# Layer-3 and transposed-score PSUM storage moved from the two pA banks to pB, with the tensor engine's per-group order and waits rearranged

A Trainium2 kernel in raw Bass, reviewed for correctness before it was run.

## The reference

~~~python
import numpy as np
import jax
import jax.numpy as jnp
def _softmax(x, axis=-1):
    return jax.nn.softmax(x, axis=axis)
def _gelu(x):
    return jax.nn.gelu(x, approximate=True)
def _silu(x):
    return jax.nn.silu(x)
def _sigmoid(x):
    return jax.nn.sigmoid(x)
def _layernorm(x, axis=-1, eps=1e-05):
    m = jnp.mean(x, axis=axis, keepdims=True)
    v = jnp.var(x, axis=axis, keepdims=True)
    return (x - m) / jnp.sqrt(v + eps)
def _scatter_add(tgt, idx, src, axis=0):
    return tgt.at[idx].add(src)
def _segment_sum(src, seg, n):
    return jax.ops.segment_sum(src, seg, n)
kernel_name = 'mk_rec_standalone_d1_rec_r8_ede5ce'
def setup_inputs(seed: int=0):
    np.random.seed(seed)
    _w = jnp.asarray
    def _rec_inputs():
        import jax
        import jax.numpy as jnp
        _rk = jax.random.key(seed)
        r_mask = jax.random.randint(jax.random.fold_in(_rk, 1), (512, 200), 0, 2, jnp.int32)
        return r_mask
    r_mask = _rec_inputs()
    def _L0_rec_setup():
        import jax, jax.numpy as jnp
        import numpy as np
        B, S, D = (512, 200, 64)
        POS_DIM = 2
        H1, H2 = (80, 40)
        NEG_INF = -1000000000.0
        key = jax.random.key(seed)
        ks = jax.random.split(key, 12)
        scale = lambda fan_in: 1.0 / np.sqrt(fan_in)
        return {'sequence_emb': jax.random.normal(ks[0], (B, S, D), dtype=jnp.float32), 'target_emb': jax.random.normal(ks[1], (B, D), dtype=jnp.float32), 'mask': jax.random.randint(ks[2], (B, S), 0, 2, dtype=jnp.int32), 'pos_emb': jax.random.normal(ks[3], (S, POS_DIM), dtype=jnp.float32) * 0.02, 'proj_w': jax.random.normal(ks[4], (D + POS_DIM, D), dtype=jnp.float32) * scale(D + POS_DIM), 'proj_b': jnp.zeros((D,), dtype=jnp.float32), 'w1': jax.random.normal(ks[5], (4 * D, H1), dtype=jnp.float32) * scale(4 * D), 'b1': jnp.zeros((H1,), dtype=jnp.float32), 'w2': jax.random.normal(ks[6], (H1, H2), dtype=jnp.float32) * scale(H1), 'b2': jnp.zeros((H2,), dtype=jnp.float32), 'w3': jax.random.normal(ks[7], (H2, 1), dtype=jnp.float32) * scale(H2), 'b3': jnp.zeros((1,), dtype=jnp.float32)}
    _L0_rec_all = _L0_rec_setup()
    _L0_rec_in = {k: v for k, v in _L0_rec_all.items() if k in ('sequence_emb', 'target_emb', 'pos_emb', 'proj_w', 'proj_b', 'w1', 'b1', 'w2', 'b2', 'w3', 'b3')}
    del _L0_rec_all
    return {'r_mask': r_mask, 'L0_rec_sequence_emb': _L0_rec_in['sequence_emb'], 'L0_rec_target_emb': _L0_rec_in['target_emb'], 'L0_rec_pos_emb': _L0_rec_in['pos_emb'], 'L0_rec_proj_w': _L0_rec_in['proj_w'], 'L0_rec_proj_b': _L0_rec_in['proj_b'], 'L0_rec_w1': _L0_rec_in['w1'], 'L0_rec_b1': _L0_rec_in['b1'], 'L0_rec_w2': _L0_rec_in['w2'], 'L0_rec_b2': _L0_rec_in['b2'], 'L0_rec_w3': _L0_rec_in['w3'], 'L0_rec_b3': _L0_rec_in['b3']}
def reference(r_mask, L0_rec_sequence_emb, L0_rec_target_emb, L0_rec_pos_emb, L0_rec_proj_w, L0_rec_proj_b, L0_rec_w1, L0_rec_b1, L0_rec_w2, L0_rec_b2, L0_rec_w3, L0_rec_b3):
    import jax
    import jax.numpy as jnp
    def _L0_rec_ref(sequence_emb, target_emb, mask, pos_emb, proj_w, proj_b, w1, b1, w2, b2, w3, b3):
        import jax, jax.numpy as jnp
        import numpy as np
        B, S, D = (512, 200, 64)
        POS_DIM = 2
        H1, H2 = (80, 40)
        NEG_INF = -1000000000.0
        tgt = jnp.broadcast_to(target_emb[:, None, :], (B, S, D))
        pos = jnp.broadcast_to(pos_emb[None, :, :], (B, S, POS_DIM))
        tgt = jnp.concatenate([tgt, pos], axis=-1) @ proj_w + proj_b
        din = jnp.concatenate([tgt, sequence_emb, tgt - sequence_emb, tgt * sequence_emb], axis=-1)
        h = jax.nn.sigmoid(din @ w1 + b1)
        h = jax.nn.sigmoid(h @ w2 + b2)
        score = (h @ w3 + b3)[..., 0]
        score = jnp.where(mask == 0, jnp.float32(NEG_INF), score)
        attn = jax.nn.softmax(score, axis=-1)
        return jnp.einsum('bs,bsd->bd', attn, sequence_emb)
    y = _L0_rec_ref(L0_rec_sequence_emb, L0_rec_target_emb, r_mask, L0_rec_pos_emb, L0_rec_proj_w, L0_rec_proj_b, L0_rec_w1, L0_rec_b1, L0_rec_w2, L0_rec_b2, L0_rec_w3, L0_rec_b3)
    return y
_drawn_inputs = setup_inputs
def setup_inputs(seed=0):
    import zlib
    import numpy as np
    out = dict(_drawn_inputs(seed))
    spreads = {'L0_rec_proj_b': (0.0, 2.0), 'L0_rec_b1': (0.0, 2.0), 'L0_rec_b2': (0.0, 2.0)}
    factors = {'L0_rec_pos_emb': 64.0}
    for name, (base, spread) in spreads.items():
        noise = np.random.default_rng([zlib.crc32(name.encode()), seed]).standard_normal(out[name].shape)
        drawn = base * np.exp(spread * noise) if base else spread * noise
        out[name] = jnp.asarray(drawn.astype(out[name].dtype))
    for name, factor in factors.items():
        out[name] = (out[name] * factor).astype(out[name].dtype)
    return out
~~~

## The kernel before

This version passed the check below.

~~~python
import concourse.bass as bass
from concourse import mybir
from contextlib import ExitStack
def din_attention_program(nc, r_mask, seq, target, pos_emb, proj_w, proj_b, w1, b1, w2, b2, w3, b3, out):
    fp32 = mybir.dt.float32
    i32 = mybir.dt.int32
    ALU = mybir.AluOpType
    ACT = mybir.ActivationFunctionType
    AX = mybir.AxisListType
    B, S, D = seq.shape
    H1, H2 = w2.shape
    POS = pos_emb.shape[1]
    P = 128
    Q = B // P
    NP = S // 2
    NQ = S // 4
    NGRP = S // 8
    BLK = 16
    NBLK = -(-S // BLK)
    TILE = 32
    NT = P // TILE
    PPT = BLK // 2 // NT
    SQ = B // TILE
    HALF = 64
    HB = H1 - HALF
    NEG_INF = -1000000000.0
    LOWEST = -3.0e38
    NX, NZA, NZB, NG, RING, SQRING = 8, 4, 2, 12, 2, 4
    def steps_of(c):
        return min(BLK, S - c * BLK)
    def pairs_of(c):
        return steps_of(c) // 2
    def last_pair(c):
        return (c * BLK + steps_of(c)) // 2 - 1
    def block_of_last_group(g):
        c = g * 8 // BLK
        return c if 0 <= g < NGRP and 4 * g + 3 == last_pair(c) else None
    L2_LAG, L3_LAG, ST_LAG = 1, 2, 3
    END = NGRP + ST_LAG
    seq_v = seq.rearrange("(q p) s d -> p q s d", p=P)
    seq_sq = seq.rearrange("(r k) (m i) (h d) -> i h r k m d", r=TILE, i=2, h=2)
    mask_v = r_mask.rearrange("(q p) s -> p q s", p=P)
    tgt_v = target.rearrange("(q p) d -> p q d", p=P)
    out_v = out.rearrange("(q p) d -> p q d", p=P)
    ctx = ExitStack()
    with ctx:
        ctx.enter_context(nc.allow_non_contiguous_dma(reason="squares of 32 features, small vectors, the position table"))
        def sb(name, shape, dt=fp32):
            return ctx.enter_context(nc.sbuf_tensor(name, shape, dt))
        def ps(name, n=512):
            return ctx.enter_context(nc.psum_tensor(name, [P, n], fp32))
        def sem(name):
            return ctx.enter_context(nc.semaphore(name))
        seq_sb = [sb(f"seq_sb{r}", [P, Q, BLK, D]) for r in range(RING)]
        squares = [sb(f"squares{r}", [P, SQ, 4, TILE]) for r in range(SQRING)]
        mask_i = sb("mask_i", [P, Q, S], i32)
        tgt_sb = sb("tgt_sb", [P, Q, D])
        pos_t = sb("pos_t", [POS, S])
        proj_t2 = sb("proj_t2", [D, 2, D])
        proj_p2 = sb("proj_p2", [POS, 2, D])
        proj_b2 = sb("proj_b2", [P, 1])
        w1_sb = sb("w1_sb", [P, 4, H1])
        w1a, w1b, w1c, w1d = (w1_sb[:, n, :] for n in range(4))
        b1_a = sb("b1_a", [1, 2, HALF])
        b1_b = sb("b1_b", [1, 8, HB])
        w2_raw = sb("w2_raw", [H1, H2])
        w2_two = sb("w2_two", [P, H2])
        b2_2 = sb("b2_2", [P, 1])
        w3_2 = sb("w3_2", [P, 1])
        b3_sb = sb("b3_sb", [P, 1])
        ident = sb("ident", [P, P])
        ones = sb("ones", [P, 1])
        first_act = sb("first_act", [P, 1])
        w_seq = sb("w_seq", [P, H1])
        wB = sb("wB", [P, 3, 2, HB])
        w_tgt2 = sb("w_tgt2", [P, P])
        tgt_t = sb("tgt_t", [D, 512])
        T2 = sb("T2", [P, 512])
        P_t = sb("P_t", [D, S])
        P_pair = sb("P_pair", [P, NP])
        UA = sb("UA", [P, 512])
        UB = sb("UB", [P, 512])
        b1_2 = sb("b1_2", [P, 2])
        VA = sb("VA", [P, S])
        VB = sb("VB", [P, NGRP])
        w2s = sb("w2s", [H1, 2, HALF])
        w2A = sb("w2A", [P, HALF])
        w2B = sb("w2B", [P, 2, HALF])
        repeat = sb("repeat", [H1, 8, HB])
        parity = sb("parity", [P, 2, 1])
        w3s = sb("w3s", [P, PPT, TILE])
        bias2 = sb("bias2", [P, 1])
        bias3 = sb("bias3", [P, 1])
        X1 = [sb(f"X1_{r}", [P, 4, 512]) for r in range(NX // 4)]
        X2 = [sb(f"X2_{r}", [P, 512]) for r in range(NX)]
        HidA = [sb(f"HidA{r}", [P, 2, 512]) for r in range(NZA)]
        HidB = [sb(f"HidB{r}", [P, 512]) for r in range(NZB)]
        G = [sb(f"G{r}", [P, 512]) for r in range(NG)]
        rows = sb("rows", [P, 512])
        masked = [sb(f"masked{r}", [P, Q, BLK + 1]) for r in range(2)]
        shifted = [sb(f"shifted{r}", [P, Q, BLK + 1]) for r in range(2)]
        E = [sb(f"E{r}", [P, Q, BLK + 1]) for r in range(2)]
        mix = sb("mix", [P, Q, BLK, D + 1])
        acc = sb("acc", [P, Q, D + 1])
        inv = sb("inv", [P, Q, 1])
        result = sb("result", [P, Q, D])
        pA = ps("pA", 1024)
        pL3, pST = pA[:, 0:512], pA[:, 512:1024]
        pB = ps("pB")
        pT = ps("pT")
        pL2 = [ps(f"pL2{i}") for i in range(4)]
        s_seq = [sem(f"seq_loaded{r}") for r in range(RING)]
        s_sq = [sem(f"squares_loaded{r}") for r in range(SQRING)]
        s_tgt = sem("target_loaded")
        s_proj = sem("projection_loaded")
        s_w1 = sem("w1_loaded")
        s_small = sem("first_biases_loaded")
        s_w2 = sem("w2_loaded")
        s_late = sem("w3_and_biases_loaded")
        s_mask = sem("mask_loaded")
        s_zero = sem("columns_cleared")
        s_set = sem("gpsimd_setup")
        s_pset = sem("tensor_setup")
        s_vset = sem("vector_setup")
        s_aset = sem("scalar_setup")
        s_x1 = sem("quad_transposed")
        s_x2 = sem("products_written")
        s_l1a = sem("layer1_first_units_done")
        s_l1b = sem("layer1_last_units_done")
        s_za = sem("targets_added_first_units")
        s_zb = sem("targets_added_last_units")
        s_ha = sem("hidden1_first_units_done")
        s_hb = sem("hidden1_last_units_done")
        s_l2 = sem("layer2_done")
        s_g = sem("hidden2_done")
        s_l3 = sem("layer3_done")
        s_rows = sem("rows_copied")
        s_st = sem("scores_transposed")
        s_fill = sem("scores_preset")
        s_soft = sem("softmax_step")
        s_exp = sem("exp_done")
        s_mix = sem("block_read")
        s_tree = sem("sum_step")
        s_sum = sem("block_summed")
        s_fin = sem("final_step")
        s_out = sem("output_stored")
        SOFT = 4
        TGT_T, P_SET, W_SET, B1_SET, V_SET, W2_SET, W3_SET, U_SET, BIAS_SET = range(1, 10)
        TGT_TR, P_MM, T_MM, B1_MM, V_MM, U_MM, W2_MM, SUM_MM = range(1, 9)
        N_PROJ, N_W1, N_SMALL, N_W2, N_LATE = 3, 2, 4, 3, 5
        block = ctx.enter_context(nc.Block())
        def load_squares(queue, g, j):
            i, h = divmod(j, 2)
            queue.dma_start(squares[g % SQRING][j * TILE:(j + 1) * TILE, :, :, :],
                            seq_sq[i, h, :, :, 4 * g:4 * g + 4, :]).then_inc(s_sq[g % SQRING], 16)
        @block.sync
        def _(sp):
            sp.dma_start(tgt_sb[:, :, :], tgt_v).then_inc(s_tgt, 16)
            sp.dma_start(proj_t2[:, :, :], proj_w[0:D, :].unsqueeze(1).to_broadcast([D, 2, D])).then_inc(s_proj, 16)
            for j in range(2):
                load_squares(sp, 0, j)
            sp.dma_start(w1_sb[0:D, :, :], w1.rearrange("(n d) h -> d n h", d=D)).then_inc(s_w1, 16)
            for h in range(2):
                sp.dma_start(proj_b2[h * D:(h + 1) * D, :], proj_b.rearrange("(d a) -> d a", a=1))\
                  .then_inc(s_small, 16)
            for j in range(4):
                load_squares(sp, 1, j)
            sp.wait_ge(s_zero, 1)
            for h in range(2):
                sp.dma_start(b2_2[h * HALF:h * HALF + H2, :], b2.rearrange("(h a) -> h a", a=1)).then_inc(s_late, 16)
                sp.dma_start(w3_2[h * HALF:h * HALF + H2, :], w3).then_inc(s_late, 16)
            sp.dma_start(b3_sb[:, :], b3.rearrange("(a b) -> a b", a=1).to_broadcast([P, 1])).then_inc(s_late, 16)
            for g in range(2, NGRP):
                if g >= SQRING:
                    sp.wait_ge(s_x1, 2 * (g - SQRING) + 2)
                for j in range(4):
                    load_squares(sp, g, j)
                if g == 2:
                    sp.dma_start(mask_i[:, :, :], mask_v).then_inc(s_mask, 16)
                if g % 2 == 1:
                    c = (g - 3) // 2
                    if c >= RING:
                        sp.wait_ge(s_mix, c - RING + 1)
                    sp.dma_start(seq_sb[c % RING][:, :, :, :], seq_v[:, :, c * BLK:(c + 1) * BLK, :])\
                      .then_inc(s_seq[c % RING], 16)
            for c in range((NGRP - 4) // 2 + 1, NBLK):
                sp.wait_ge(s_mix, c - RING + 1)
                n = steps_of(c)
                sp.dma_start(seq_sb[c % RING][:, :, 0:n, :], seq_v[:, :, c * BLK:c * BLK + n, :])\
                  .then_inc(s_seq[c % RING], 16)
            sp.wait_ge(s_fin, 2)
            sp.dma_start(out_v, result[:, :, :]).then_inc(s_out, 16)
            sp.wait_ge(s_out, 16)
        @block.scalar
        def _(act):
            act.dma_start(proj_p2[:, :, :], proj_w[D:D + POS, :].unsqueeze(1).to_broadcast([POS, 2, D]))\
               .then_inc(s_proj, 16)
            act.dma_start(pos_t[:, :], pos_emb.rearrange("s j -> j s")).then_inc(s_proj, 16)
            for j in range(2, 4):
                load_squares(act, 0, j)
            act.dma_start(w1_sb[D:2 * D, :, :], w1.rearrange("(n d) h -> d n h", d=D)).then_inc(s_w1, 16)
            b1_row = b1.rearrange("(a h) -> a h", a=1)
            act.dma_start(b1_a[:, :, :], b1_row[:, 0:HALF].unsqueeze(1).to_broadcast([1, 2, HALF])).then_inc(s_small, 16)
            act.dma_start(b1_b[:, :, :], b1_row[:, HALF:H1].unsqueeze(1).to_broadcast([1, 8, HB])).then_inc(s_small, 16)
            act.wait_ge(s_set, 1)
            nc.scalar.activation(first_act[:, :], ones[:, :], ACT.Tanh)
            act.wait_ge(s_pset, T_MM)
            nc.scalar.activation(T2[:, :], pT[:, :], ACT.Copy).then_inc(s_aset, 1)
            act.dma_start(w2_raw[:, :], w2).then_inc(s_w2, 16)
            for h in range(2):
                act.dma_start(w2_two[h * HALF:(h + 1) * HALF, :], w2[0:HALF, :]).then_inc(s_w2, 16)
            def first_units(u):
                act.wait_ge(s_za, u + 1)
                for i in range(2):
                    h = HidA[u % NZA][:, i, :]
                    last = nc.scalar.activation(h, h, ACT.Tanh, scale=0.5, bias=VA[:, 4 * u + i:4 * u + i + 1])
                last.then_inc(s_ha, 1)
            def second_layer(p):
                act.wait_ge(s_l2, p // 4 + 1)
                if p >= NG:
                    act.wait_ge(s_l3, (p - NG) * 2 // BLK + 1)
                if p == 0:
                    act.wait_ge(s_vset, BIAS_SET)
                nc.scalar.activation(G[p % NG][:, :], pL2[p % 4][:, :], ACT.Tanh, scale=0.5, bias=bias2[:, 0:1])\
                  .then_inc(s_g, 1)
            for n in range(END):
                g = n - L2_LAG
                if 0 <= g < NGRP:
                    act.wait_ge(s_zb, g + 1)
                    nc.scalar.activation(HidB[g % NZB][:, :], HidB[g % NZB][:, :], ACT.Tanh, scale=0.5,
                                         bias=VB[:, g:g + 1]).then_inc(s_hb, 1)
                if n < NGRP:
                    first_units(2 * n)
                if 0 <= g < NGRP:
                    for j in range(4):
                        second_layer(4 * g + j)
                c = block_of_last_group(n - L3_LAG)
                if c is not None:
                    act.wait_ge(s_l3, c + 1)
                    if c > 0:
                        act.wait_ge(s_st, c)
                    nc.scalar.activation(rows[:, :].rearrange("p (r k) -> p r k", k=SQ), pL3.rearrange("p (k r) -> p r k", r=TILE), ACT.Identity, bias=bias3[:, 0:1]).then_inc(s_rows, 1)
                if n < NGRP:
                    first_units(2 * n + 1)
                c = block_of_last_group(n - ST_LAG)
                if c is not None:
                    act.wait_ge(s_soft, SOFT * c + 3)
                    if c >= 2:
                        act.wait_ge(s_sum, c - 1)
                    w = steps_of(c) + 1
                    nc.scalar.activation(E[c % 2][:, :, 0:w], shifted[c % 2][:, :, 0:w], ACT.Exp).then_inc(s_exp, 1)
        @block.tensor
        def _(pe):
            pe.wait_ge(s_tgt, 16)
            pe.wait_ge(s_set, 2)
            for q in range(Q):
                last = nc.tensor.transpose(pA[0:D, q * P:(q + 1) * P], tgt_sb[:, q, :], ident[:, :])
            last.then_inc(s_pset, 1)
            pe.wait_ge(s_proj, 16 * N_PROJ)
            nc.tensor.matmul(pL2[0][:, 0:S], proj_p2[:, :, :].rearrange("k a m -> k (a m)"), pos_t[:, :],
                             start=True, stop=True).then_inc(s_pset, 1)
            pe.wait_ge(s_vset, TGT_T)
            nc.tensor.matmul(pT[:, :], proj_t2[:, :, :].rearrange("k a m -> k (a m)"), tgt_t[:, :],
                             start=True, stop=True).then_inc(s_pset, 1)
            pe.wait_ge(s_small, 16 * N_SMALL)
            nc.tensor.matmul(pL2[3][:, 0:1], b1_a[:, :, :].rearrange("k a m -> k (a m)"), ones[0:1, :],
                             start=True, stop=True)
            nc.tensor.matmul(pL2[3][:, 1:2], b1_b[:, :, :].rearrange("k a m -> k (a m)"), ones[0:1, :],
                             start=True, stop=True).then_inc(s_pset, 1)
            def wB_2d(n):
                return wB[:, n, :, :].rearrange("k a m -> k (a m)")
            def setup_biases():
                pe.wait_ge(s_vset, W_SET)
                nc.tensor.matmul(pL2[1][:, 0:S], w_tgt2[0:D, :], P_t[:, :], start=True, stop=True)
                for j in range(4):
                    last = nc.tensor.matmul(pL2[2][32 * j:32 * j + 32, 0:NGRP], wB_2d(2), P_pair[:, j:NP:4],
                                            start=True, stop=True)
                last.then_inc(s_pset, 1)
            def setup_targets():
                pe.wait_ge(s_aset, 1)
                nc.tensor.matmul(pL2[0][:, :], w_tgt2[0:D, :], T2[0:D, :], start=True, stop=True)
                nc.tensor.matmul(pB[:, :], w_tgt2[D:2 * D, :], T2[D:2 * D, :], start=True, stop=True)\
                  .then_inc(s_pset, 1)
            def setup_layer2():
                pe.wait_ge(s_vset, V_SET)
                pe.wait_ge(s_set, 3)
                pe.wait_ge(s_w2, 16 * N_W2)
                nc.tensor.matmul(pL2[2][:, 0:H2], repeat[HALF:H1, :, :].rearrange("k a m -> k (a m)"),
                                 w2_raw[HALF:H1, :], start=True, stop=True).then_inc(s_pset, 1)
                pe.wait_ge(s_vset, W3_SET)
                nc.tensor.matmul(pL2[1][:, 0:1], w2s[:, :, :].rearrange("k a m -> k (a m)"), ones[0:H1, :],
                                 start=True, stop=True)
                nc.tensor.matmul(pL2[1][:, 8:9], w3s[0:H2, 0, 0:1].to_broadcast([H2, P]), ones[0:H2, :],
                                 start=True, stop=True).then_inc(s_pset, 1)
            def x1(p):
                return X1[p // 4 % 2][:, p % 4, :]
            def x2(p):
                return X2[p % NX][:, :]
            def layer1_first(u):
                pe.wait_ge(s_x2, 2 * u + 2)
                if u >= 1:
                    pe.wait_ge(s_za, u)
                for w, x in ((w_seq[:, 0:HALF], x1), (w1_sb[:, 3, 0:HALF], x2)):
                    for k in range(2):
                        for i in range(2):
                            half = slice(i * D, (i + 1) * D)
                            last = nc.tensor.matmul(pA[k * HALF:(k + 1) * HALF, i * 512:(i + 1) * 512], w[half, :],
                                                    x(2 * u + k)[half, :], start=(x is x1), stop=(x is x2))
                last.then_inc(s_l1a, 1)
            def layer1_last(g):
                if g >= 1:
                    pe.wait_ge(s_zb, g)
                for n, x in ((0, x1), (1, x2)):
                    for j in range(4):
                        last = nc.tensor.matmul(pB[32 * j:32 * j + 32, :], wB_2d(n), x(4 * g + j),
                                                start=(n == 0), stop=(n == 1))
                last.then_inc(s_l1b, 1)
            def layer2_first(g):
                if g >= 1:
                    pe.wait_ge(s_g, 4 * g)
                else:
                    pe.wait_ge(s_vset, BIAS_SET)
                for k in range(2):
                    u = 2 * g + k
                    pe.wait_ge(s_ha, u + 1)
                    for i in range(2):
                        for r in range(2):
                            half = slice(r * HALF, (r + 1) * HALF)
                            nc.tensor.matmul(pL2[2 * k + r][i * HALF:(i + 1) * HALF, :], w2A[half, :],
                                             HidA[u % NZA][half, i, :], start=True, stop=False)
            def layer2_last(g):
                pe.wait_ge(s_hb, g + 1)
                for j in range(4):
                    quarter = slice(32 * j, 32 * j + 32)
                    last = nc.tensor.matmul(pL2[j][:, :], w2B[quarter, :, :].rearrange("k a m -> k (a m)"),
                                            HidB[g % NZB][quarter, :], start=False, stop=True)
                last.then_inc(s_l2, 1)
            def layer3(c, quads):
                pe.wait_ge(s_za, quads)
                if c > 0:
                    pe.wait_ge(s_rows, c)
                pe.wait_ge(s_g, last_pair(c) + 1)
                per = pairs_of(c) // NT
                for k in range(per):
                    for j in range(NT):
                        p = c * BLK // 2 + j * per + k
                        last = nc.tensor.matmul(pL3[j * TILE:(j + 1) * TILE, :], w3s[:, k, :], G[p % NG][:, :],
                                                start=(k == 0), stop=(k == per - 1))
                last.then_inc(s_l3, 1)
            def transpose_scores(c, quads):
                pe.wait_ge(s_za, quads)
                if c > 0:
                    pe.wait_ge(s_soft, SOFT * c)
                pe.wait_ge(s_rows, c + 1)
                for q in range(Q):
                    last = nc.tensor.transpose(pST[:, q * P:(q + 1) * P], rows[:, q * P:(q + 1) * P], ident[:, :])
                last.then_inc(s_st, 1)
            setup_biases()
            setup_targets()
            pe.wait_ge(s_vset, U_SET)
            for n in range(END):
                if n < NGRP:
                    c = block_of_last_group(n - 1 - L3_LAG)
                    if c is not None:
                        pe.wait_ge(s_rows, c + 1)
                    c = block_of_last_group(n - 1 - ST_LAG)
                    if c is not None:
                        pe.wait_ge(s_soft, SOFT * (c + 1))
                    layer1_first(2 * n)
                g = n - L2_LAG
                if 0 <= g < NGRP:
                    layer2_first(g)
                if n < NGRP:
                    layer1_first(2 * n + 1)
                if n == 0:
                    setup_layer2()
                if 0 <= g < NGRP:
                    layer2_last(g)
                c = block_of_last_group(n - ST_LAG)
                if c is not None:
                    transpose_scores(c, min(2 * n + 2, NQ))
                c = block_of_last_group(n - L3_LAG)
                if c is not None:
                    layer3(c, min(2 * n + 2, NQ))
                if n < NGRP:
                    layer1_last(n)
        @block.gpsimd
        def _(pool):
            nc.gpsimd.memset(ones[:, :], 1.0)
            nc.gpsimd.memset(ident[:, :], 0.0).then_inc(s_set, 1)
            pool.wait_ge(s_set, 1)
            nc.gpsimd.affine_select(out=ident[:, :], in_=ident[:, :], compare_op=ALU.not_equal, fill=1.0, base=0,
                                    pattern=[[-1, P]], channel_multiplier=1).then_inc(s_set, 1)
            pool.wait_ge(s_set, 2)
            nc.gpsimd.tensor_copy(repeat[HALF:H1, :, :], ident[HALF:H1, HALF:H1].unsqueeze(1).to_broadcast([HB, 8, HB]))\
              .then_inc(s_set, 1)
            pool.wait_ge(s_set, 3)
            for r in range(2):
                nc.gpsimd.memset(masked[r][:, :, 1:BLK + 1], NEG_INF).then_inc(s_fill, 1)
            nc.gpsimd.memset(acc[:, :, :], 0.0).then_inc(s_tree, 1)
            steps = 1
            for c in range(NBLK):
                n = steps_of(c)
                e = E[c % 2]
                pool.wait_ge(s_exp, c + 1)
                pool.wait_ge(s_seq[c % RING], 16 * (c // RING + 1))
                if c == 0:
                    pool.wait_ge(s_tree, steps)
                else:
                    pool.wait_ge(s_sum, c)
                if c + 2 < NBLK:
                    nc.gpsimd.memset(masked[c % 2][:, :, 1:BLK + 1], NEG_INF).then_inc(s_fill, 1)
                nc.gpsimd.tensor_tensor(mix[:, :, 0:n, 0:D], seq_sb[c % RING][:, :, 0:n, :],
                                        e[:, :, 1:n + 1].unsqueeze(3).to_broadcast([P, Q, n, D]), ALU.mult)\
                  .then_inc(s_mix, 1)
                nc.gpsimd.tensor_copy(mix[:, :, 0:n, D], e[:, :, 1:n + 1]).then_inc(s_tree, 1)
                nc.gpsimd.tensor_tensor(acc[:, :, :], acc[:, :, :], e[:, :, 0:1].to_broadcast([P, Q, D + 1]), ALU.mult)\
                  .then_inc(s_tree, 1)
                steps += 2
                pool.wait_ge(s_mix, c + 1)
                while n > 1:
                    n //= 2
                    pool.wait_ge(s_tree, steps)
                    nc.gpsimd.tensor_tensor(mix[:, :, 0:n, :], mix[:, :, 0:n, :], mix[:, :, n:2 * n, :], ALU.add)\
                      .then_inc(s_tree, 1)
                    steps += 1
                pool.wait_ge(s_tree, steps)
                nc.gpsimd.tensor_tensor(acc[:, :, :], acc[:, :, :], mix[:, :, 0, :], ALU.add).then_inc(s_sum, 1)
        @block.vector
        def _(dve):
            nc.vector.memset(b2_2[:, :], 0.0)
            nc.vector.memset(w3_2[:, :], 0.0).then_inc(s_zero, 1)
            nc.vector.memset(wB[:, :, :, :], 0.0).then_inc(s_zero, 1)
            nc.vector.memset(w2s[:, :, :], 0.0)
            nc.vector.memset(w2A[:, :], 0.0)
            nc.vector.memset(w2B[:, :, :], 0.0)
            nc.vector.memset(w3s[:, :, :], 0.0)
            nc.vector.memset(masked[0][:, :, 0:1], LOWEST)
            def transpose_quad(u):
                g, k = divmod(u, 2)
                dve.wait_ge(s_sq[g % SQRING], 64 * (g // SQRING + 1))
                if g >= 2:
                    dve.wait_ge(s_l1b, g - 1)
                nc.vector.transpose(X1[g % 2][:, 2 * k:2 * k + 2, :],
                                    squares[g % SQRING][:, :, 2 * k:2 * k + 2, :].rearrange("p k m d -> p m k d"))\
                  .then_inc(s_x1, 1)
            def products(u):
                dve.wait_ge(s_x1, u + 1)
                for p in (2 * u, 2 * u + 1):
                    if p >= NX:
                        dve.wait_ge(s_l1b, (p - NX) // 4 + 1)
                    nc.vector.scalar_tensor_tensor(out=X2[p % NX][:, :], in0=pT[:, :], scalar=P_pair[:, p:p + 1],
                                                   in1=X1[p // 4 % 2][:, p % 4, :], op0=ALU.add, op1=ALU.mult)\
                      .then_inc(s_x2, 1)
            dve.wait_ge(s_pset, TGT_TR)
            nc.vector.tensor_copy(tgt_t[:, :].rearrange("d (k r) -> d k r", r=TILE),
                                  pA[0:D, 0:512].rearrange("d (r k) -> d k r", k=SQ)).then_inc(s_vset, 1)
            dve.wait_ge(s_pset, P_MM)
            dve.wait_ge(s_small, 16 * N_SMALL)
            nc.vector.tensor_scalar(P_t[:, :], pL2[0][0:D, 0:S], proj_b2[0:D, 0:1], None, ALU.add)
            for h in range(2):
                half = slice(h * D, (h + 1) * D)
                last = nc.vector.tensor_scalar(P_pair[half, :], pL2[0][half, h:S:2], proj_b2[half, 0:1], None, ALU.add)
            last.then_inc(s_vset, 1)
            dve.wait_ge(s_w1, 16 * N_W1)
            for h, n, h0, h1 in ((0, 2, 0, HALF), (1, 8, HALF, H1)):
                half = slice(h * D, (h + 1) * D)
                nc.vector.tensor_tensor(w_tgt2[half, :].rearrange("p (n h) -> p n h", n=n),
                                        w1_sb[half, 0, h0:h1].unsqueeze(1).to_broadcast([D, n, h1 - h0]),
                                        w1_sb[half, 2, h0:h1].unsqueeze(1).to_broadcast([D, n, h1 - h0]), ALU.add)
            nc.vector.tensor_tensor(w_seq[:, :], w1b, w1c, ALU.subtract)
            dve.wait_ge(s_zero, 2)
            for h in range(2):
                half = slice(h * D, (h + 1) * D)
                nc.vector.tensor_tensor(wB[half, 0, h, :], w1_sb[half, 1, HALF:H1], w1_sb[half, 2, HALF:H1],
                                        ALU.subtract)
                nc.vector.tensor_copy(wB[half, 1, h, :], w1_sb[half, 3, HALF:H1])
                last = nc.vector.tensor_tensor(wB[half, 2, h, :], w1_sb[half, 0, HALF:H1], w1_sb[half, 2, HALF:H1],
                                               ALU.add)
            last.then_inc(s_vset, 1)
            transpose_quad(0)
            dve.wait_ge(s_vset, W_SET)
            dve.wait_ge(s_aset, 1)
            products(0)
            dve.wait_ge(s_pset, B1_MM)
            nc.vector.tensor_copy(b1_2[:, :], pL2[3][:, 0:2]).then_inc(s_vset, 1)
            dve.wait_ge(s_vset, B1_SET)
            dve.wait_ge(s_pset, V_MM)
            for h in range(2):
                half = slice(h * HALF, (h + 1) * HALF)
                nc.vector.tensor_scalar(VA[half, 0:S - 2 * h], pL2[1][half, 2 * h:S], b1_2[half, 0:1], 0.5,
                                        ALU.add, ALU.mult)
            nc.vector.tensor_scalar(VB[:, :], pL2[2][:, 0:NGRP], b1_2[:, 1:2], 0.5, ALU.add, ALU.mult).then_inc(s_vset, 1)
            dve.wait_ge(s_w2, 16 * N_W2)
            nc.vector.tensor_scalar(w2A[:, 0:H2], w2_two[:, :], 0.5, None, ALU.mult)
            for i in range(2):
                last = nc.vector.tensor_scalar(w2s[:, i, 0:H2], w2_raw[:, :], 0.5, None, ALU.mult)
            last.then_inc(s_vset, 1)
            dve.wait_ge(s_late, 16 * N_LATE)
            flat = w3s[:, :, :].rearrange("p k c -> p (k c)")
            for i in range(2):
                half = slice(i * HALF, i * HALF + H2)
                last = nc.vector.tensor_scalar(flat[half, i::TILE + 2],
                                               w3_2[half, :].to_broadcast([H2, PPT]), 0.5, None, ALU.mult)
            last.then_inc(s_vset, 1)
            dve.wait_ge(s_pset, U_MM)
            nc.vector.tensor_copy(UA[:, :], pL2[0][:, :])
            nc.vector.tensor_copy(UB[:, :], pB[:, :]).then_inc(s_vset, 1)
            transpose_quad(1)
            products(1)
            def layer2_weights():
                dve.wait_ge(s_set, 2)
                nc.vector.tensor_reduce(parity[:, :, :], ident[:, :].rearrange("p (j i h) -> p i j h", j=4, i=2), AX.XY,
                                        ALU.add).then_inc(s_zero, 1)
                dve.wait_ge(s_zero, 3)
                dve.wait_ge(s_pset, W2_MM)
                for i in range(2):
                    nc.vector.tensor_scalar(w2B[:, i, 0:H2], pL2[2][:, 0:H2], parity[:, i, :], 0.5, ALU.mult, ALU.mult)
                dve.wait_ge(s_pset, SUM_MM)
                nc.vector.tensor_scalar(bias2[:, :], pL2[1][:, 0:1], b2_2[:, 0:1], 0.5, ALU.add, ALU.mult)
                nc.vector.tensor_tensor(bias3[:, :], pL2[1][:, 8:9], b3_sb[:, :], ALU.add).then_inc(s_vset, 1)
            new_max = pST.rearrange("p (q x) -> p q x", q=Q)[:, :, TILE - 1:TILE]
            def softmax_step(c):
                n = steps_of(c)
                x = n // NT
                scores = pST.rearrange("p (q j x) -> p q j x", q=Q, j=NT)[:, :, :, 0:x]
                dve.wait_ge(s_st, c + 1)
                dve.wait_ge(s_fill, c + 1)
                if c == 0:
                    dve.wait_ge(s_mask, 16)
                nc.vector.copy_predicated(
                    masked[c % 2][:, :, 1:n + 1].rearrange("p q (j x) -> p q j x", j=NT),
                    mask_i[:, :, c * BLK:c * BLK + n].rearrange("p q (j x) -> p q j x", j=NT),
                    scores).then_inc(s_soft, 1)
                dve.wait_ge(s_soft, SOFT * c + 1)
                nc.vector.tensor_reduce(new_max, masked[c % 2][:, :, 0:n + 1], AX.X, ALU.max).then_inc(s_soft, 1)
                dve.wait_ge(s_soft, SOFT * c + 2)
                if c >= 2:
                    dve.wait_ge(s_exp, c - 1)
                nc.vector.tensor_tensor(shifted[c % 2][:, :, 0:n + 1], masked[c % 2][:, :, 0:n + 1],
                                        new_max.to_broadcast([P, Q, n + 1]), ALU.subtract).then_inc(s_soft, 1)
                nc.vector.tensor_copy(masked[(c + 1) % 2][:, :, 0:1], new_max).then_inc(s_soft, 1)
            def targets_first(u):
                dve.wait_ge(s_l1a, u + 1)
                if u >= NZA:
                    dve.wait_ge(s_l2, (u - NZA) // 2 + 1)
                nc.vector.tensor_tensor(HidA[u % NZA][:, :, :], pA[:, :].rearrange("p (i b) -> p i b", i=2),
                                        UA[:, :].unsqueeze(1).to_broadcast([P, 2, 512]), ALU.add).then_inc(s_za, 1)
            def targets_last(g):
                dve.wait_ge(s_l1b, g + 1)
                if g >= NZB:
                    dve.wait_ge(s_l2, g - NZB + 1)
                nc.vector.tensor_tensor(HidB[g % NZB][:, :], pB[:, :], UB[:, :], ALU.add).then_inc(s_zb, 1)
            dve.wait_ge(s_vset, U_SET)
            for n in range(END):
                if 0 <= n - 1 < NGRP:
                    targets_last(n - 1)
                if n + 1 < NGRP:
                    transpose_quad(2 * n + 2)
                if n < NGRP:
                    targets_first(2 * n)
                if n + 1 < NGRP:
                    products(2 * n + 2)
                    transpose_quad(2 * n + 3)
                if n < NGRP:
                    targets_first(2 * n + 1)
                if n == 0:
                    layer2_weights()
                c = block_of_last_group(n - ST_LAG)
                if c is not None:
                    softmax_step(c)
                if n + 1 < NGRP:
                    products(2 * n + 3)
            dve.wait_ge(s_sum, NBLK)
            nc.vector.reciprocal(inv[:, :, :], acc[:, :, D:D + 1]).then_inc(s_fin, 1)
            dve.wait_ge(s_fin, 1)
            nc.vector.tensor_tensor(result[:, :, :], acc[:, :, 0:D], inv[:, :, :].to_broadcast([P, Q, D]), ALU.mult)\
              .then_inc(s_fin, 1)
_INS = ['r_mask', 'L0_rec_sequence_emb', 'L0_rec_target_emb', 'L0_rec_pos_emb', 'L0_rec_proj_w', 'L0_rec_proj_b',
        'L0_rec_w1', 'L0_rec_b1', 'L0_rec_w2', 'L0_rec_b2', 'L0_rec_w3', 'L0_rec_b3']
def kernel(**inputs):
    import numpy as _np
    import concourse.bacc as _bacc
    from concourse import mybir as _mybir
    from concourse.bass_utils import run_bass_kernel_spmd as _run
    nc = _bacc.Bacc("TRN2", target_bir_lowering=False, num_devices=1)
    arrays, args = {}, []
    for name in _INS:
        a = _np.ascontiguousarray(inputs[name])
        arrays[f"in_{name}"] = a
        args.append(nc.dram_tensor(f"in_{name}", a.shape, _mybir.dt.from_np(a.dtype), kind="ExternalInput").ap())
    b, _, d = inputs['L0_rec_sequence_emb'].shape
    out = nc.dram_tensor("out_dram", (b, d), _mybir.dt.float32, kind="ExternalOutput").ap()
    din_attention_program(nc, *args, out)
    r = _run(nc, [arrays], core_ids=[0])
    return r.results[0]["out_dram"]
~~~

## The change

The third layer's scores and their transposes used to borrow the two banks of `pA`, so the first-layer matmuls of the next group had to wait for the score copy and the softmax. The change puts both in `pB`, which is idle between `targets_last` and the next `layer1_last`. Transposes and layer 3 move to just after the first `layer1_first` of a step. The waits for the copied rows and the softmax move down to just before `layer1_last`, so the first-unit matmuls run without that stall.

~~~diff
--- before.py
+++ after.py
@@ -104,10 +104,10 @@
         acc = sb("acc", [P, Q, D + 1])
         inv = sb("inv", [P, Q, 1])
         result = sb("result", [P, Q, D])
         pA = ps("pA", 1024)
-        pL3, pST = pA[:, 0:512], pA[:, 512:1024]
         pB = ps("pB")
+        pL3, pST = pB[:, :], pB[:, :]
         pT = ps("pT")
         pL2 = [ps(f"pL2{i}") for i in range(4)]
         s_seq = [sem(f"seq_loaded{r}") for r in range(RING)]
         s_sq = [sem(f"squares_loaded{r}") for r in range(SQRING)]
@@ -334,10 +334,10 @@
                     quarter = slice(32 * j, 32 * j + 32)
                     last = nc.tensor.matmul(pL2[j][:, :], w2B[quarter, :, :].rearrange("k a m -> k (a m)"),
                                             HidB[g % NZB][quarter, :], start=False, stop=True)
                 last.then_inc(s_l2, 1)
-            def layer3(c, quads):
-                pe.wait_ge(s_za, quads)
+            def layer3(c, groups):
+                pe.wait_ge(s_zb, groups)
                 if c > 0:
                     pe.wait_ge(s_rows, c)
                 pe.wait_ge(s_g, last_pair(c) + 1)
                 per = pairs_of(c) // NT
@@ -346,10 +346,10 @@
                         p = c * BLK // 2 + j * per + k
                         last = nc.tensor.matmul(pL3[j * TILE:(j + 1) * TILE, :], w3s[:, k, :], G[p % NG][:, :],
                                                 start=(k == 0), stop=(k == per - 1))
                 last.then_inc(s_l3, 1)
-            def transpose_scores(c, quads):
-                pe.wait_ge(s_za, quads)
+            def transpose_scores(c, groups):
+                pe.wait_ge(s_zb, groups)
                 if c > 0:
                     pe.wait_ge(s_soft, SOFT * c)
                 pe.wait_ge(s_rows, c + 1)
                 for q in range(Q):
@@ -359,15 +359,15 @@
             setup_targets()
             pe.wait_ge(s_vset, U_SET)
             for n in range(END):
                 if n < NGRP:
-                    c = block_of_last_group(n - 1 - L3_LAG)
-                    if c is not None:
-                        pe.wait_ge(s_rows, c + 1)
-                    c = block_of_last_group(n - 1 - ST_LAG)
-                    if c is not None:
-                        pe.wait_ge(s_soft, SOFT * (c + 1))
                     layer1_first(2 * n)
+                c = block_of_last_group(n - ST_LAG)
+                if c is not None:
+                    transpose_scores(c, min(n, NGRP))
+                c = block_of_last_group(n - L3_LAG)
+                if c is not None:
+                    layer3(c, min(n, NGRP))
                 g = n - L2_LAG
                 if 0 <= g < NGRP:
                     layer2_first(g)
                 if n < NGRP:
@@ -375,15 +375,15 @@
                 if n == 0:
                     setup_layer2()
                 if 0 <= g < NGRP:
                     layer2_last(g)
-                c = block_of_last_group(n - ST_LAG)
-                if c is not None:
-                    transpose_scores(c, min(2 * n + 2, NQ))
-                c = block_of_last_group(n - L3_LAG)
-                if c is not None:
-                    layer3(c, min(2 * n + 2, NQ))
-                if n < NGRP:
+                if n < NGRP:
+                    c = block_of_last_group(n - L3_LAG)
+                    if c is not None:
+                        pe.wait_ge(s_rows, c + 1)
+                    c = block_of_last_group(n - ST_LAG)
+                    if c is not None:
+                        pe.wait_ge(s_soft, SOFT * (c + 1))
                     layer1_last(n)
         @block.gpsimd
         def _(pool):
             nc.gpsimd.memset(ones[:, :], 1.0)
~~~

## The check

The check is the build for the chip, then a run in the instruction-level simulator with its race detector on. The run must end, and the outputs must be finite and agree with the reference within bounds. The ways it can end:

A. it passes
B. a data race: two accesses to the same memory (SBUF, PSUM or DRAM) that nothing orders, a PSUM bank conflict among them
C. a semaphore race: a wait that different increments can meet, or an increment or clear that is not ordered with a wait and can change what the wait sees
D. deadlock or hang: instructions wait on each other for ever, whether the build finds the cycle, the simulator stops, or the run times out
E. NaN or inf turns up in an output or on the way
F. wrong values: finite, but they differ from the reference by more than the check allows
G. a read of memory that was never written or still holds another tile's data, or an access out of bounds
H. the build refuses the kernel: no space, an operand or instruction that the hardware rules do not allow, or a check of the builder such as low-precision accumulation
I. the chip stops the program with an error

## The review, before the run

**Schedule.** `block_of_last_group(g)` returns a block for g = 1, 3, …, 23 (c = 0..11) and for g = 24 (c = 12, the short block: 8 steps, last pair 99). With `L3_LAG` = 2 and `ST_LAG` = 3, `layer3` runs at n = 3, 5, …, 25 and 26. `transpose_scores` runs at n = 4, 6, …, 26 and 27. Up to n = 25 the two alternate. At n = 26 both run: transpose of block 11, then layer 3 of block 12.

**pB, n < 25.** Writers are `layer1_last`, `layer3`, `transpose_scores` and DVE's `new_max`. Readers are `targets_last`, ACT's rows copy and `softmax_step`.
- Odd n: `layer3(c, n)` waits `s_zb >= n`, so `targets_last(n-1)` has finished reading. `layer1_last(n)` then waits `s_rows >= c + 1`, so ACT has read the scores.
- Even n: `transpose_scores(c, n)` has the same `s_zb` wait. `layer1_last(n)` waits `s_soft >= SOFT * (c + 1)`, which covers all four softmax instructions, including both later reads of `new_max`.
- The next odd step's `layer3` inherits that softmax wait from PE order.

These steps are safe.

**pB, the tail (least trust).** From n = 25 the `if n < NGRP` block holding the `s_rows` and `s_soft` waits no longer runs.
- n = 25: `layer3(11, 25)` waits `s_zb >= 25`. The softmax of block 10 was waited for at n = 24. Safe.
- n = 26: `transpose_scores(11, 25)` waits `s_soft >= 44` and `s_rows >= 12`, then fills pB and raises `s_st` to 12.
- PE goes straight on to `layer3(12, 25)`. Its waits are `s_zb >= 25`, `s_rows >= 12` and `s_g >= 100`.
- All three are already met. ACT issues second-layer pairs 96..99 before the rows copy of block 11, and PE has just waited for that copy.
- Nothing sits between the two calls.

So four `start=True` matmuls overwrite all 128 partitions × 512 columns of pB. Meanwhile DVE, released by the same `s_st`, runs `copy_predicated` from `pST`. It then writes `new_max` into pB and reads it twice. Nothing makes PE wait for `s_soft >= 48` before `layer3(12)`; that wait comes only in `transpose_scores(12)` at n = 27.

ACT's rows copy of block 12 waits only `s_l3 >= 13` and `s_st >= 12`. Its read of pB is therefore also unordered with DVE's `new_max` writes. The Trainium skill's PSUM page also makes two engines on one bank and quadrant a collision, even at different addresses.

The earlier version ran the same pair at n = 26, but `pL3` and `pST` were different banks of `pA`.

**Deadlock.**
- n = 3: `layer3(0)` needs `s_zb` 3 (first thing in DVE n = 3, from `layer1_last(2)`) and `s_g` 8 (ACT n = 2).
- n = 4: `transpose_scores(0)` needs `s_zb` 4. `layer1_last(4)` needs `s_soft` 4. DVE's softmax needs `s_l1a` 10, and `layer1_first(9)` precedes `layer1_last(4)` on PE.
- `second_layer` waits on `s_l3`, which now rises earlier.
- `min(n, NGRP)` gives 25 at the end, and `targets_last(24)` at n = 25 supplies it.

No cycle found.

**Other points.**
- `pA` is now used only by the first-layer units after setup. `s_za >= u` orders `layer1_first` against `targets_first`.
- Setup's use of `pB` ends before `U_SET`, which PE waits for.
- PSUM is 2 + 1 + 1 + 4 = 8 banks, unchanged.
- Accumulation groups in pB each close before the next opens in the same quadrant; the four row strips are separate quadrants.
- Semaphore increments are unchanged, each with one producing engine or the same DMA ring as before.
- Shapes and access patterns of `pL3` and `pST` are still [128, 512]. Numerics are unchanged.

If the detector missed it, block 11's scores would be overwritten and the values would be wrong.

A 3%, B 91%, C 1%, D 1%, E 1%, F 2%, G 0.5%, H 0.3%, I 0.2%.

Forecast: B

## The result

The version failed with a data race.

~~~text
PsumBankConflict: PSUM bank conflict (core 0): DVE READ(pB) and the earlier PE WRITE(pB) both use PSUM bank 2, partitions 0-31, and nothing orders them: the earlier instruction is PE instruction #1063 and engine DVE is only synchronized with PE instructions through #1062. Two engines may not access one 2048-byte PSUM bank within the same 32-partition quadrant at the same time, reads included and whether or not their bytes overlap (here partitions 0-31 on PE and 0-127 on DVE): the bank is one single-ported RAM per partition and the hardware does not arbitrate. On trn2 the NEFF runs to completion and NRT reports TRAINIUM_NC_ERROR_TYPE_PSUM_COLLISION (NRT_EXEC_COMPLETED_WITH_ERR, code 1004), a colliding read can return corrupted data and a colliding Activation or DVE write is mostly dropped; measured for every pairing of a PE write, an Activation read or write and a DVE read or write in one block, clean across quadrants and across banks. Order the two with a semaphore wait, or put them on different banks. (neuron-cc's scheduler fences such pairs, in a pass concourse does not run; Tile serializes the accesses to each PSUM bank.)
Prior Instruction I-2184 :  PE Matmult wait:S[hidden2_done]>=100 out=[dt.float32@pB_set:[[512, 32], [1, 512]]] in=[dt.float32@G0_set:[[512, 128], [1, 512]], dt.float32@w3s_set:[[64, 128], [1, 32]]] start_tensor_calc=True stop_tensor_calc=True tile_size=(128, 32) tile_position=(0, 0) 
Current Instruction I-3203 : DVE CopyPredicated wait:S[scores_preset]>=12 out=[dt.float32@masked1_set+1:[[68, 128], [17, 4], [1, 16]]] in=[dt.int32@mask_i_set+176:[[800, 128], [200, 4], [1, 16]], dt.float32@pB_set:[[512, 128], [32, 16], [1, 4]]]  update:S[softmax_step]++1
~~~

## The repair

A later version passed the same check. Against the failing version:

~~~diff
--- before.py
+++ after.py
@@ -231,17 +231,12 @@
                                          bias=VB[:, g:g + 1]).then_inc(s_hb, 1)
                 if n < NGRP:
                     first_units(2 * n)
-                if 0 <= g < NGRP:
-                    for j in range(4):
-                        second_layer(4 * g + j)
                 c = block_of_last_group(n - L3_LAG)
                 if c is not None:
                     act.wait_ge(s_l3, c + 1)
                     if c > 0:
                         act.wait_ge(s_st, c)
                     nc.scalar.activation(rows[:, :].rearrange("p (r k) -> p r k", k=SQ), pL3.rearrange("p (k r) -> p r k", r=TILE), ACT.Identity, bias=bias3[:, 0:1]).then_inc(s_rows, 1)
-                if n < NGRP:
-                    first_units(2 * n + 1)
                 c = block_of_last_group(n - ST_LAG)
                 if c is not None:
                     act.wait_ge(s_soft, SOFT * c + 3)
@@ -249,6 +244,11 @@
                         act.wait_ge(s_sum, c - 1)
                     w = steps_of(c) + 1
                     nc.scalar.activation(E[c % 2][:, :, 0:w], shifted[c % 2][:, :, 0:w], ACT.Exp).then_inc(s_exp, 1)
+                if 0 <= g < NGRP:
+                    for j in range(4):
+                        second_layer(4 * g + j)
+                if n < NGRP:
+                    first_units(2 * n + 1)
         @block.tensor
         def _(pe):
             pe.wait_ge(s_tgt, 16)
@@ -338,7 +338,7 @@
             def layer3(c, groups):
                 pe.wait_ge(s_zb, groups)
                 if c > 0:
-                    pe.wait_ge(s_rows, c)
+                    pe.wait_ge(s_soft, SOFT * c)
                 pe.wait_ge(s_g, last_pair(c) + 1)
                 per = pairs_of(c) // NT
                 for k in range(per):
@@ -559,6 +559,9 @@
                     transpose_quad(2 * n + 2)
                 if n < NGRP:
                     targets_first(2 * n)
+                c = block_of_last_group(n - ST_LAG)
+                if c is not None:
+                    softmax_step(c)
                 if n + 1 < NGRP:
                     products(2 * n + 2)
                     transpose_quad(2 * n + 3)
@@ -566,9 +569,6 @@
                     targets_first(2 * n + 1)
                 if n == 0:
                     layer2_weights()
-                c = block_of_last_group(n - ST_LAG)
-                if c is not None:
-                    softmax_step(c)
                 if n + 1 < NGRP:
                     products(2 * n + 3)
             dve.wait_ge(s_sum, NBLK)
~~~

## Which parts matter

Each of these was run through the same check:

- only the part of the repair at lines 234 to 236 (from `if 0 <= g < NGRP:`) of the failing version: deadlocked ("DeadlockException: Deadlock detected! / simulate(): machine quiescent with 17 timeline(s) still parked — deadlock: /   core 0 I-101: parked on SemWait { wait: SyncWait { sync_type: semaphore, id: 134, ant_name: Some("block_read"), wait_mode: sem_ge_imm, wait_value: Some(1), wait_reg: None }, receive_overhead_ns: 0 }")
- only the part of the repair at lines 243 to 244 (from `if n < NGRP:`) of the failing version: deadlocked ("DeadlockException: Deadlock detected! / simulate(): machine quiescent with 33 timeline(s) still parked — deadlock: /   core 0 I-101: parked on SemWait { wait: SyncWait { sync_type: semaphore, id: 134, ant_name: Some("block_read"), wait_mode: sem_ge_imm, wait_value: Some(1), wait_reg: None }, receive_overhead_ns: 0 }")
- only the part of the repair at lines 252 to 252 (from `@block.tensor`) of the failing version: failed with a data race ("RaceCondition: Single-core race (core 0) / READ(HidA1) without proper synchronization with prior op WRITE(HidA1) which is Activation instruction #15, but this READ is only synchronized with Activation instructions through #9. / Prior Instruction I-230 : ACT Activation wait:S[targets_added_first_units]>=2 out=[dt.float32@HidA1_set:[[1024, 128], [1, 512]]] in=[dt.float32@HidA1_set:[[1024, 128], [1, 512]], dt.float32@VA_set+4:[[200, 128], [1, 1]], 0.5, 0] func=ActivationFunctionType.Tanh ")
- only the part of the repair at lines 341 to 341 (from `pe.wait_ge(s_rows, c)`) of the failing version: passed the check
- only the part of the repair at lines 562 to 562 (from `if n + 1 < NGRP:`) of the failing version: failed with a data race, as before
- only the part of the repair at lines 569 to 571 (from `c = block_of_last_group(n - ST_LAG)`) of the failing version: deadlocked ("DeadlockException: Deadlock detected! / simulate(): machine quiescent with 9 timeline(s) still parked — deadlock: /   core 0 I-101: parked on SemWait { wait: SyncWait { sync_type: semaphore, id: 134, ant_name: Some("block_read"), wait_mode: sem_ge_imm, wait_value: Some(1), wait_reg: None }, receive_overhead_ns: 0 }")

## Why

**The fault.** The change points both score views at one bank: `pL3, pST = pB[:, :], pB[:, :]`. In the earlier version they were the two different banks of `pA`, so `layer3` could start while the vector engine was still in `softmax_step`.

On a shared bank, `layer3(c)` must come after all of `softmax_step(c - 1)`. In the failing version that order comes, up to n = 25, from `pe.wait_ge(s_soft, SOFT * (c + 1))` just before `layer1_last(n)`, which sits under `if n < NGRP:`, and from the `s_zb` wait in `layer3`, because DVE runs `targets_last(n - 1)` after that softmax. With `NGRP` = 25 the first stops after n = 24, and `min(n, NGRP)` holds the second at 25.

`block_of_last_group` gives blocks for groups 1, 3, …, 23 and for 24. At n = 26 it therefore yields block 11 for `ST_LAG` and block 12 for `L3_LAG`. PE issues `transpose_scores(11, 25)` and, with nothing between, `layer3(12, 25)`. The waits of `layer3(12)` are these:
- `s_zb >= 25` was already waited for in the transpose.
- `pe.wait_ge(s_rows, c)` is `s_rows >= 12`, also already waited for there.
- `s_g >= 100` is met too, because ACT issues pairs 96 to 99 at n = 25 ahead of block 11's rows copy.

None of them concerns block 11's softmax.

The message shows this pair. The PE matmul waits `hidden2_done>=100`, which is `last_pair(12) + 1`, and reads `G0`, which is pair 96 modulo 12. The DVE `CopyPredicated` waits `scores_preset>=12`, uses `masked1` and starts in `mask_i` at 176 = 11 × 16, so it is block 11. DVE is synchronised through PE #1062, which fits the last transpose that raises `s_st`. The conflicting matmul is #1063, the next one.

**What cures it.** One line decides: in `layer3`, `pe.wait_ge(s_rows, c)` becomes `pe.wait_ge(s_soft, SOFT * c)`. Run alone, it passed.

For block 12 it waits for `s_soft >= 48`, so all four DVE instructions of block 11 are done before the bank is overwritten. This is a true ordering, not only a silenced check. It also orders ACT's rows copy of block 12 after those DVE accesses, because that copy waits for `s_l3 >= 13`.

Dropping the `s_rows` wait is safe, since `transpose_scores(c - 1)` has already made PE wait for `s_rows >= c`. For blocks 1 to 11 the new wait adds nothing: the `layer1_last` of the preceding even step waited for the same value.

**What has nothing to do with it.** The rest moves `softmax_step` earlier on DVE, and moves `second_layer` and `first_units(2 * n + 1)` later on ACT. The parts that ran are halves of moves:
- A deletion alone removes work that others wait for, and each of those three runs deadlocked.
- An insertion alone repeats work. The ACT one raced on `HidA1`; the DVE one failed with a data race, as before.

So those runs say nothing against the complete moves. The moves without the new wait were not run. By the code they add no wait on PE, so `layer3(12)` would still not be ordered after block 11's softmax.

**Not settled.** The failing run's message names one conflict. The ACT read of block 12 against DVE's `new_max` writes appears in no printed message, though the code leaves it unordered too. No run shows what the complete moves do for speed.

## On a chip

Yes, it can do harm on a chip: the skill's PSUM page says the hardware does not arbitrate two engines on one bank and quadrant, raises `PSUM_COLLISION` (status 1004) and mostly returns wrong data to a colliding read. Even without a same-cycle collision, the code lets `layer3(12)` overwrite block 11's scores before DVE has read them. How often the timing would meet on a chip is not shown.

## The review in hindsight

The review named the right case and the exact pair of instructions. The deciding step was to list which blocks fall due at each n and then look past the main range: "From n = 25 the `if n < NGRP` block holding the `s_rows` and `s_soft` waits no longer runs."

It then put n = 26 down as two back-to-back calls and tested each wait of `layer3(12)` with numbers: `s_zb >= 25`, `s_rows >= 12`, `s_g >= 100`. It found that none of them covers `s_soft >= 48`. The tool's `hidden2_done>=100` and `scores_preset>=12` are the two sides it described.

It also explained why the earlier version was safe with the same pair: `pL3` and `pST` were different banks of `pA`. The wait it named as missing is the one the repair adds.

No real flaw shows. Its second claim, ACT's read against DVE's `new_max` writes, agrees with the code but appears in no printed message.

## What to carry to other kernels

When two buffers are merged into one PSUM bank, list every pair of accesses that the old separation left unordered, and find the wait that now orders each pair. Then walk the drain trips of a software pipeline by number: a wait under a guard such as `if n < NGRP:` is no longer run once the guard turns false, so events that fall due later are not waited for there. A shorter last block can also bring two stages that used to alternate into the same trip. Look for a wait at the instruction that overwrites the bank, and check its value on each trip: the `s_zb` wait in `layer3` stands there too, but `min(n, NGRP)` keeps it at 25. Here the single line that waits on `s_soft` in `layer3` passed the check.
